# A change to a kernel

A Trainium2 kernel in raw Bass. Each change is traced through the code before it is run; then its result is given, and at the end why.

## The inputs

The reference program's inputs, by name, type and shape:

~~~text
x: float32 [64, 128, 128]
adj: float32 [128, 128]
L0_gnn_Wg0: float32 [128, 128]
L0_gnn_bg0: float32 [128]
L0_gnn_Wg1: float32 [128, 128]
L0_gnn_bg1: float32 [128]
L0_gnn_Wih: float32 [4, 512, 128]
L0_gnn_Whh: float32 [4, 512, 128]
L0_gnn_bih: float32 [4, 512]
L0_gnn_bhh: float32 [4, 512]
L1_gnn_W: float32 [128, 384]
~~~

## The kernel

This version passes the check below.

~~~python
from contextlib import ExitStack
import concourse.bass as bass
from concourse import mybir
class Turn:
    def __init__(self, number, register=None, stride=0):
        self.number, self.register, self.stride = number, register, stride
    def times(self, per, plus=0):
        fixed = self.number * per + plus
        return fixed if self.register is None else self.register * (self.stride * per) + fixed
    def ring(self, size, later=0):
        return (self.number + later) % size
def turns(engine, first, loop_from, loop_to, last, unroll):
    for n in range(first, loop_from):
        yield Turn(n)
    with engine.Fori(0, (loop_to - loop_from + 1) // unroll) as i:
        for u in range(unroll):
            yield Turn(loop_from + u, i, unroll)
    for n in range(loop_to + 1, last + 1):
        yield Turn(n)
class Step:
    def __init__(self, p, k, stream, start, done, forgets):
        self.p, self.k, self.stream, self.start, self.done, self.forgets = p, k, stream, start, done, forgets
        self.first, self.last = k == 0, k == p - 1
def gnn_lstm_attention(nc, x, adj, Wg0, bg0, Wg1, bg1, Wih, Whh, bih, bhh, Wqkv, out):
    F32, F32R = mybir.dt.float32, mybir.dt.float32r
    ALU, ACT, AX_X = mybir.AluOpType, mybir.ActivationFunctionType, mybir.AxisListType.X
    B, T, D = x.shape
    SKIPS = Wih.shape[0]
    HEADS, HD = 4, D // 4
    EPS = 1e-5
    MASKED = -3e38
    GB = 4
    GC = GB * T
    NG = B // GB
    BANK = 512
    GATE_I, GATE_F, GATE_G, GATE_O = range(4)
    FIRST_STEP = (GATE_I, GATE_G, GATE_O)
    LATER_STEP = (GATE_F, GATE_I, GATE_G, GATE_O)
    VW = 64
    TILE_GRAPHS = {1: 4, 2: 8, 3: 8, 4: 16}
    WINDOWS = {p: T // p for p in TILE_GRAPHS}
    COLS = {p: TILE_GRAPHS[p] * WINDOWS[p] for p in TILE_GRAPHS}
    PAIRS = {p: B // (2 * TILE_GRAPHS[p]) for p in TILE_GRAPHS}
    STEPS_BEFORE, FORGETS_BEFORE, total, forgets = {}, {}, 0, 0
    for p in TILE_GRAPHS:
        STEPS_BEFORE[p], FORGETS_BEFORE[p] = total, forgets
        total += PAIRS[p] * 2 * p
        forgets += PAIRS[p] * 2 * (p - 1)
    ALL_STEPS = total
    PAIR_GROUPS = 2 * TILE_GRAPHS[SKIPS] // GB
    WEIGHT_LOADS = 7
    SPARE = 4
    def seen(n):
        return n + SPARE
    ctx = ExitStack()
    with ctx:
        def sb(name, shape, dt=F32):
            return ctx.enter_context(nc.sbuf_tensor(name, shape, dt))
        def sem(name):
            return ctx.enter_context(nc.semaphore(name))
        counters = []
        def counter(name):
            counters.append(sem(name))
            return counters[-1]
        bank = ctx.enter_context(nc.psum_tensor("bank", [128, 8, BANK], F32))
        seq_hi = sb("seq_hi", [D, B * T], F32R)
        seq_lo = sb("seq_lo", [D, B * T], F32R)
        wih_hi = sb("wih_hi", [D, SKIPS, 4 * D], F32R)
        wih_lo = sb("wih_lo", [D, SKIPS, 4 * D], F32R)
        whh_hi = sb("whh_hi", [D, SKIPS - 1, 4 * D], F32R)
        whh_lo = sb("whh_lo", [D, SKIPS - 1, 4 * D], F32R)
        state_hi = sb("state_hi", [D, 2, BANK], F32R)
        state_lo = sb("state_lo", [D, 2, BANK], F32R)
        ident = sb("ident", [128, 128])
        adj_nat = sb("adj_nat", [T, T])
        adj_t = sb("adj_t", [T, T])
        mask = sb("mask", [T, T])
        w0 = sb("w0", [D, D])
        w1 = sb("w1", [D, D])
        wqkv = sb("wqkv", [D, 3 * D])
        b0_rows = sb("b0_rows", [128, D])
        b1_rows = sb("b1_rows", [128, D])
        b0_term = sb("b0_term", [D, T])
        b_in = sb("b_in", [SKIPS * 4, 2, D])
        b_sum = sb("b_sum", [SKIPS * 4, D])
        gate_bias = sb("gate_bias", [D, SKIPS * 4])
        minus_half = sb("minus_half", [128, GB])
        eps = sb("eps", [128, GB])
        early = sb("early", [128, 28 * BANK])
        late = sb("late", [128, 18 * BANK])
        def part(region, at, n):
            return region[:, at * BANK:(at + n) * BANK].rearrange("p (n c) -> p n c", c=BANK)
        x_tile = part(early, 0, 2)
        ax_sb = part(early, 2, 2)
        h0_pre = part(early, 4, 1)
        h0 = part(early, 5, 2)
        u_sb = part(early, 7, 2)
        h1 = part(early, 9, 2)
        w_nat = early[:, 11 * BANK:18 * BANK]
        w_half = part(early, 18, 2)
        gates = late[:, 0:8 * BANK].rearrange("p (s g c) -> p s g c", s=2, g=4)
        cell = part(late, 8, 2)
        kept = part(late, 10, 2)
        added = part(late, 12, 2)
        tanh_cell = part(late, 14, 2)
        state = part(late, 16, 2)
        x_res = part(early, 0, 1)[:, 0]
        h_sum = part(early, 1, 1)[:, 0]
        resid = part(early, 2, 1)[:, 0]
        x1_t = part(early, 3, 1)[:, 0]
        x1 = part(early, 4, 3)
        q_t = part(early, 7, 3)
        v_aug = early[:, 10 * BANK:16 * BANK].rearrange("p (r b h w) -> p r b h w", r=3, b=GB, h=HEADS)
        k_exp = early[:, 16 * BANK:28 * BANK].rearrange("p (r h c) -> p r h c", r=3, h=HEADS)
        masked = part(late, 0, 2)
        prob = part(late, 2, 2)
        prob_t = part(late, 4, 2)
        y = part(late, 6, 3)
        out_tile = part(late, 9, 1)[:, 0]
        attended = part(late, 10, 1)[:, 0].rearrange("p (n c) -> p n c", c=D)
        stats = sb("stats", [128, GB, 6])
        moments = sb("moments", [128, 2, GB, 2])
        var_eps = sb("var_eps", [128, 2, GB])
        rstd = sb("rstd", [128, 2, GB])
        shift = sb("shift", [128, 2, GB])
        neg_max = sb("neg_max", [128, 2, HEADS])
        rec = sb("rec", [128, 2, HEADS])
        AX, H0, U, H1 = range(4)
        GATES_AT = 4
        TRANSPOSES, K_AND_V, Q, SCORES, PROB_T, WEIGHED = 0, 1, 2, 3, 5, 6
        carrier = sem("carrier")
        adj_in = sem("adj_in")
        weights_in = sem("weights_in")
        lstm_in = sem("lstm_in")
        consts_made = sem("consts_made")
        setup_mm = sem("setup_mm")
        setup_out = sem("setup_out")
        mask_made = sem("mask_made")
        bsum_made = sem("bsum_made")
        wt_made = sem("wt_made")
        wt_half = counter("wt_half")
        wt_hi = sem("wt_hi")
        wt_lo = counter("wt_lo")
        x_in = [sem(f"x_in_{n}") for n in "01"]
        ax_made = counter("ax_made")
        ax_out = counter("ax_out")
        h0_made = counter("h0_made")
        h0_biased = counter("h0_biased")
        h0_out = counter("h0_out")
        u_made = counter("u_made")
        u_out = counter("u_out")
        h1_made = counter("h1_made")
        h1_out = counter("h1_out")
        h1_hi = counter("h1_hi")
        h1_lo = counter("h1_lo")
        gate_made = [counter(f"gate_made_{g}") for g in "ifgo"]
        gate_active = [counter(f"gate_active_{g}") for g in "ifgo"]
        term_made = counter("term_made")
        cell_made = counter("cell_made")
        tanh_made = counter("tanh_made")
        state_made = counter("state_made")
        state_hi_made = counter("state_hi_made")
        state_lo_made = counter("state_lo_made")
        ones_made = sem("ones_made")
        res_in = sem("res_in")
        hsum_made = counter("hsum_made")
        ht_made = counter("ht_made")
        resid_made = counter("resid_made")
        bn_made = [counter(f"bn_made_{norm}") for norm in "12"]
        mom_made = [counter(f"mom_made_{norm}") for norm in "12"]
        eps_made = [counter(f"eps_made_{norm}") for norm in "12"]
        rstd_made = [counter(f"rstd_made_{norm}") for norm in "12"]
        shift_made = [counter(f"shift_made_{norm}") for norm in "12"]
        x1_made = counter("x1_made")
        x1t_made = counter("x1t_made")
        x1t_out = counter("x1t_out")
        k_made = counter("k_made")
        k_spread = counter("k_spread")
        q_made = counter("q_made")
        q_out = counter("q_out")
        v_made = counter("v_made")
        v_out = counter("v_out")
        scores_made = counter("scores_made")
        masked_made = counter("masked_made")
        max_made = counter("max_made")
        prob_made = counter("prob_made")
        probt_made = counter("probt_made")
        probt_out = counter("probt_out")
        weighed_made = counter("weighed_made")
        rec_made = counter("rec_made")
        attended_made = counter("attended_made")
        y_made = counter("y_made")
        out_made = counter("out_made")
        stored = counter("stored")
        def graph_turns(engine):
            return turns(engine, 0, 4, NG - 1, NG + 3, 2)
        def attention_turns(engine):
            return turns(engine, 0, 2, NG - 3, NG + 1, 3)
        def exists(turn, back=0):
            return 0 <= turn.number - back < NG
        def slot_exists(g, b, back):
            return 0 <= g.number * GB + b - back < B
        def ring_back(g, b, back):
            n = g.number * GB + b - back
            return (n // GB) % 3, n % GB
        def seq_cols(seq, s):
            p = s.p
            tile = seq[:, bass.ds(s.start, TILE_GRAPHS[p] * T)]
            if p == 1:
                return tile
            if T % p == 0:
                return tile.rearrange("d (w p) -> d w p", p=p)[:, :, s.k]
            return tile.rearrange("d (b t) -> d b t", t=T)[:, :, s.k:s.k + p * (WINDOWS[p] - 1) + 1:p]
        def shaped(ap, p):
            ap = ap[:, 0:COLS[p]]
            return ap if T % p == 0 else ap.rearrange("d (b w) -> d b w", w=WINDOWS[p])
        def first_lstm_step(g):
            return Step(1, 0, g.ring(2), g.times(GC, -4 * GC), g.times(1, -3), None)
        def step_of(p, pair, k, stream):
            width = TILE_GRAPHS[p] * T
            return Step(p, k, stream, pair.times(2 * width, stream * width),
                        pair.times(2 * p, STEPS_BEFORE[p] + 2 * k + stream + 1),
                        pair.times(2 * (p - 1), FORGETS_BEFORE[p] + 2 * (k - 1) + stream + 1))
        def step_before(s, pair):
            if s.stream == 1:
                return step_of(s.p, pair, s.k, 0)
            if not s.first:
                return step_of(s.p, pair, s.k - 1, 1)
            if pair.number > 0:
                return step_of(s.p, Turn(pair.number - 1, pair.register, pair.stride), s.p - 1, 1)
            return step_of(s.p - 1, Turn(PAIRS[s.p - 1] - 1), s.p - 2, 1) if s.p > 2 else None
        def lstm_pairs(engine, p):
            yield Turn(0)
            with engine.Fori(0, PAIRS[p] - 1) as i:
                yield Turn(1, i, 1)
        SLOTS_AFTER = {0: [0], 2: [1], 3: [2, 3], 5: [4], 6: [5, 6, 7]}
        PE_SLOTS_AFTER = {**SLOTS_AFTER, 6: [5, 6], 7: [7]}
        POOL_SLOTS_AFTER = {0: [0], 2: [1], 3: [2, 3, 4], 6: [5, 6, 7, 8]}
        def lstm_phase(engine, lstm_step, attention_slot, slots_after=SLOTS_AFTER):
            for p in range(2, SKIPS):
                for pair in lstm_pairs(engine, p):
                    for k in range(p):
                        for stream in (0, 1):
                            lstm_step(step_of(p, pair, k, stream), pair)
            for pair in (Turn(0), Turn(1)):
                for k in range(SKIPS):
                    for stream in (0, 1):
                        lstm_step(step_of(SKIPS, pair, k, stream), pair)
                        if pair.number == 1:
                            for slot in slots_after.get(2 * k + stream, []):
                                attention_slot(Turn(slot // GB - 2), slot % GB)
        def transfers(turn, later=0):
            return turn.times(8, 8 * later + 16 - 8 * turn.ring(2, later))
        WT = [("ih", 0)] + [(kind, p) for p in range(1, SKIPS) for kind in ("ih", "hh")]
        WT_TURN = {2: (None, 0), NG: (1, 2), NG + 1: (3, 4), NG + 2: (5, 6)}
        WT_BANK = (4, AX, AX, AX, H0, AX, H0)
        def weights_now(turn, late_in_turn):
            n = WT_TURN.get(turn.number, (None, None))[late_in_turn]
            return [] if n is None else [n]
        def matrix_at(n):
            kind, p = WT[n]
            return 4 * (p if kind == "ih" else SKIPS + p - 1)
        def lstm_weights(kind, p):
            return (wih_hi[:, p], wih_lo[:, p]) if kind == "ih" else (whh_hi[:, p - 1], whh_lo[:, p - 1])
        def alone(engine):
            engine.sem_inc(carrier, 1)
        def by_head(ap):
            return ap.rearrange("p (h c) -> p h c", h=HEADS)
        def by_graph(ap):
            return ap.rearrange("p (b c) -> p b c", b=GB)
        def of(n, width=T):
            return slice(n * width, (n + 1) * width)
        block = ctx.enter_context(nc.Block())
        @block.sync
        def _(sp):
            sp.dma_start(adj_nat[:], adj).then_inc(adj_in, 16)
            def load_x(g):
                sp.wait_ge(ax_made, seen(g.times(1, -1)))
                sp.dma_start(by_graph(x_tile[:, g.ring(2)]),
                             x[bass.ds(g.times(GB), GB)].rearrange("b t d -> t b d")).then_inc(x_in[g.ring(2)], 16)
            sp.dma_start(by_graph(x_tile[:, 0]), x[0:GB].rearrange("b t d -> t b d")).then_inc(x_in[0], 16)
            sp.dma_start(w0[:], Wg0).then_inc(weights_in, 16)
            sp.dma_start(b0_rows[:], bg0.rearrange("(o d) -> o d", o=1).broadcast_to([128, D])).then_inc(weights_in, 16)
            sp.dma_start(w1[:], Wg1).then_inc(weights_in, 16)
            sp.dma_start(b1_rows[:], bg1.rearrange("(o d) -> o d", o=1).broadcast_to([128, D])).then_inc(weights_in, 16)
            sp.dma_start(b_in[:, 0], bih.rearrange("p (g k) -> (p g) k", g=4)).then_inc(weights_in, 16)
            sp.dma_start(b_in[:, 1], bhh.rearrange("p (g k) -> (p g) k", g=4)).then_inc(weights_in, 16)
            sp.dma_start(wqkv[:], Wqkv).then_inc(weights_in, 16)
            for s in counters:
                sp.sem_inc(s, SPARE)
            load_x(Turn(1))
            sp.dma_start(w_nat[:, 0:4 * BANK].rearrange("k (n d) -> k n d", d=D),
                         Wih.rearrange("p (g k) d -> k (p g) d", g=4)).then_inc(lstm_in, 16)
            sp.dma_start(w_nat[:, 4 * BANK:7 * BANK].rearrange("k (n d) -> k n d", d=D),
                         Whh[1:SKIPS].rearrange("p (g k) d -> k (p g) d", g=4)).then_inc(lstm_in, 16)
            for g in turns(sp, 2, 2, NG - 1, NG - 1, 2):
                load_x(g)
            sp.wait_ge(h1_lo, seen(NG))
            for g in turns(sp, -2, 2, NG - 3, NG + 1, 3):
                if exists(g, -2):
                    sp.wait_ge(resid_made, seen(g.times(1, 2)))
                    sp.dma_start(by_graph(x_res), x[bass.ds(g.times(GB, 2 * GB), GB)].rearrange("b t d -> t b d")).then_inc(res_in, 16)
                if exists(g, 2):
                    sp.wait_ge(out_made, seen(g.times(1, -1)))
                    sp.dma_start(out[bass.ds(g.times(GB, -2 * GB), GB)].rearrange("b t d -> t b d"),
                                 by_graph(out_tile)).then_inc(stored, 16)
            sp.wait_ge(stored, seen(16 * NG))
        @block.gpsimd
        def _(pool):
            nc.gpsimd.memset(ident[:], 1.0).then_inc(consts_made, 1)
            pool.wait_ge(consts_made, 1)
            nc.gpsimd.affine_select(out=ident[:], in_=ident[:], compare_op=ALU.is_equal, fill=0.0, base=0,
                                    pattern=[[-1, 128]], channel_multiplier=1).then_inc(consts_made, 1)
            nc.gpsimd.memset(eps[:], EPS)
            nc.gpsimd.memset(minus_half[:], -0.5)
            def lstm_step(s, pair=None):
                pool.wait_ge(state_hi_made, seen(s.done))
                alone(pool)
                hi, lo = (seq_cols(seq_hi, s), seq_cols(seq_lo, s)) if s.last else (
                    shaped(state_hi[:, s.stream], s.p), shaped(state_lo[:, s.stream], s.p))
                nc.gpsimd.tensor_tensor(lo, shaped(state[:, s.stream], s.p), hi.bitcast(F32),
                                        ALU.subtract).then_inc(state_lo_made, 1)
                if s.p == SKIPS and pair.number == 0:
                    share = 18 * BANK // (2 * SKIPS)
                    at = 10 * BANK + (2 * s.k + s.stream) * share
                    nc.gpsimd.memset(early[:, at:at + share], 0.0).then_inc(ones_made, 1)
                    if s.last and s.stream == 1:
                        pool.wait_ge(ones_made, 2 * SKIPS)
                        nc.gpsimd.memset(v_aug[:, :, :, :, HD:HD + 1], 1.0).then_inc(ones_made, 1)
            def weights_lo(n):
                hi, lo = lstm_weights(*WT[n])
                pool.wait_ge(wt_hi, n + 1)
                nc.gpsimd.tensor_tensor(lo, w_half[:, n % 2], hi.bitcast(F32), ALU.subtract).then_inc(wt_lo, 1)
            for g in graph_turns(pool):
                for n in weights_now(g, 0):
                    weights_lo(n)
                if exists(g, 3):
                    pool.wait_ge(h1_hi, seen(g.times(1, -2)))
                    alone(pool)
                    cols = bass.ds(g.times(GC, -3 * GC), GC)
                    nc.gpsimd.tensor_tensor(seq_lo[:, cols], h1[:, g.ring(2, -3)],
                                            seq_hi[:, cols].bitcast(F32), ALU.subtract).then_inc(h1_lo, 1)
                for n in weights_now(g, 1):
                    weights_lo(n)
                if exists(g, 4):
                    lstm_step(first_lstm_step(g))
            def inverse_deviation(norm, count):
                pool.wait_ge(mom_made[norm], seen(count))
                nc.gpsimd.tensor_tensor(var_eps[:, norm], moments[:, norm, :, 1], eps[:], ALU.add).then_inc(eps_made[norm], 1)
                pool.wait_ge(eps_made[norm], seen(count))
                nc.gpsimd.tensor_tensor(rstd[:, norm], var_eps[:, norm], minus_half[:], ALU.pow).then_inc(rstd_made[norm], 1)
            def normalize(norm, dst, src, made):
                for b in range(GB):
                    last = nc.gpsimd.tensor_scalar(dst[:, of(b)], src[:, of(b)], rstd[:, norm, b:b + 1],
                                                   shift[:, norm, b:b + 1], ALU.mult, ALU.add)
                last.then_inc(made, 1)
            def attention_slot(g, b):
                if b == 0 and exists(g, -2):
                    if g.number == -2:
                        pool.wait_ge(state_lo_made, seen(STEPS_BEFORE[SKIPS] + 2 * SKIPS))
                    elif g.number == PAIR_GROUPS - 2:
                        pool.wait_ge(state_lo_made, seen(ALL_STEPS))
                    pool.wait_ge(ht_made, seen(g.times(1, 2)))
                    alone(pool)
                    cols = bass.ds(g.times(GC, 2 * GC), GC)
                    nc.gpsimd.tensor_tensor(h_sum, seq_hi[:, cols].bitcast(F32),
                                            seq_lo[:, cols].bitcast(F32), ALU.add).then_inc(hsum_made, 1)
                if b == 1 and exists(g, 2):
                    inverse_deviation(1, g.times(1, -1))
                if b == 2 and exists(g, -2):
                    inverse_deviation(0, g.times(1, 3))
                if slot_exists(g, b, 4):
                    ring, slot = ring_back(g, b, 4)
                    pool.wait_ge(attended_made, seen(g.times(GB, b - 3)))
                    nc.gpsimd.tensor_tensor(y[:, ring, of(slot)], attended[:, b % 2],
                                            x1[:, ring, of(slot)], ALU.add).then_inc(y_made, 1)
                if b == 2 and exists(g, 2):
                    pool.wait_ge(shift_made[1], seen(g.times(1, -1)))
                    pool.wait_ge(stored, seen(g.times(16, -32)))
                    alone(pool)
                    normalize(1, out_tile, y[:, g.ring(3, -2)], out_made)
                if b == 3 and exists(g, -2):
                    pool.wait_ge(shift_made[0], seen(g.times(1, 3)))
                    pool.wait_ge(x1t_made, seen(g.times(1, 0)))
                    if g.number >= 1:
                        pool.wait_ge(y_made, seen(g.times(GB, 0)))
                    alone(pool)
                    normalize(0, x1[:, g.ring(3, 2)], resid, x1_made)
            lstm_phase(pool, lstm_step, attention_slot, POOL_SLOTS_AFTER)
            for g in attention_turns(pool):
                for b in range(1 if g.number == 0 else 0, GB):
                    attention_slot(g, b)
        @block.scalar
        def _(act):
            def activate(s, gate):
                act.wait_ge(gate_made[gate], seen(s.forgets if gate == GATE_F else s.done))
                n = (s.p - 1) * 4 + gate
                nc.scalar.activation(gates[:, s.stream, gate, 0:COLS[s.p]], bank[:, GATES_AT + gate, 0:COLS[s.p]],
                                     ACT.Tanh, bias=gate_bias[:, n:n + 1],
                                     scale=1.0 if gate == GATE_G else 0.5).then_inc(gate_active[gate], 1)
            def tanh_of_cell(s):
                act.wait_ge(cell_made, seen(s.done))
                nc.scalar.activation(tanh_cell[:, s.stream, 0:COLS[s.p]], cell[:, s.stream, 0:COLS[s.p]],
                                     ACT.Tanh, scale=0.5).then_inc(tanh_made, 1)
            def activate_gates(s, before=None):
                if before and not s.first:
                    tanh_of_cell(before)
                for n, gate in enumerate(FIRST_STEP if s.first else LATER_STEP):
                    if gate == GATE_O:
                        act.wait_ge(state_made, seen(s.done - 2))
                    activate(s, gate)
                    if before and s.first and n == 1 - s.stream:
                        tanh_of_cell(before)
            def halve_weights(n):
                act.wait_ge(wt_made, n + 1)
                act.wait_ge(wt_lo, seen(n - 1))
                nc.scalar.activation(w_half[:, n % 2], bank[:, WT_BANK[n]], ACT.Copy, scale=0.5).then_inc(wt_half, 1)
            for g in graph_turns(act):
                for n in weights_now(g, 0):
                    halve_weights(n)
                if exists(g):
                    act.wait_ge(ax_made, seen(g.times(1, 1)))
                    act.wait_ge(h0_made, seen(g.times(1, -1)))
                    nc.scalar.activation(ax_sb[:, g.ring(2)], bank[:, AX], ACT.Copy).then_inc(ax_out, 1)
                if exists(g, 1):
                    act.wait_ge(h0_biased, seen(g.times(1, 0)))
                    act.wait_ge(u_made, seen(g.times(1, -2)))
                    nc.scalar.activation(h0[:, g.ring(2, -1)], h0_pre[:, 0], ACT.Relu).then_inc(h0_out, 1)
                if exists(g, 3):
                    act.wait_ge(h1_made, seen(g.times(1, -2)))
                    act.wait_ge(h1_lo, seen(g.times(1, -4)))
                    nc.scalar.activation(h1[:, g.ring(2, -3)], bank[:, H1], ACT.Relu, scale=2.0).then_inc(h1_out, 1)
                for n in weights_now(g, 1):
                    halve_weights(n)
                if g.number == 2:
                    act.wait_ge(setup_out, 3)
                if exists(g, 4):
                    activate_gates(first_lstm_step(g))
                    tanh_of_cell(first_lstm_step(g))
            def attention_slot(g, b):
                if slot_exists(g, b, 1):
                    m = (b - 1) % 2
                    act.wait_ge(max_made, seen(g.times(GB, b)))
                    act.wait_ge(probt_made, seen(g.times(GB, b - 2)))
                    for h in range(HEADS):
                        last = nc.scalar.activation(by_head(prob[:, m])[:, h], by_head(masked[:, m])[:, h],
                                                    ACT.Exp, bias=neg_max[:, m, h:h + 1])
                    last.then_inc(prob_made, 1)
                if slot_exists(g, b, 2):
                    m = b % 2
                    act.wait_ge(probt_made, seen(g.times(GB, b - 1)))
                    act.wait_ge(weighed_made, seen(g.times(GB, b - 3)))
                    nc.scalar.activation(prob_t[:, m], bank[:, PROB_T], ACT.Copy).then_inc(probt_out, 1)
                if b == 0 and exists(g, -1):
                    act.wait_ge(x1t_made, seen(g.times(1, 2)))
                    act.wait_ge(v_made, seen(g.times(1, 1)))
                    nc.scalar.activation(x1_t, bank[:, TRANSPOSES], ACT.Copy).then_inc(x1t_out, 1)
                if b == 2 and exists(g, -1):
                    nxt = g.ring(3, 1)
                    act.wait_ge(k_made, seen(g.times(1, 2)))
                    if g.number >= 2:
                        act.wait_ge(scores_made, seen(g.times(GB, -4)))
                    act.wait_ge(ones_made, 2 * SKIPS + 1)
                    for h in range(HEADS):
                        rows = of(h, HD)
                        last = nc.scalar.activation(k_exp[rows, nxt, h], bank[rows, K_AND_V], ACT.Copy)
                    last.then_inc(k_spread, 1)
                    act.wait_ge(q_made, seen(g.times(1, 2)))
                    nc.scalar.activation(q_t[:, nxt], bank[:, Q], ACT.Copy, scale=HD ** -0.5).then_inc(q_out, 1)
            def lstm_step(s, pair):
                if s.p < SKIPS or pair.number == 0 or s.first and s.stream == 0:
                    activate_gates(s, step_before(s, pair))
                else:
                    activate_gates(s)
                if s.p == SKIPS and pair.number == 1:
                    tanh_of_cell(s)
            lstm_phase(act, lstm_step, attention_slot)
            for g in attention_turns(act):
                for b in range(GB):
                    attention_slot(g, b)
        @block.vector
        def _(dve):
            def rows_of(p_ap, n):
                return p_ap.rearrange("p (o c) -> p o c", o=1).broadcast_to([128, n, p_ap.shape[1]])
            dve.wait_ge(setup_mm, 1)
            nc.vector.tensor_copy(adj_t[:], bank[:, 4, 0:T]).then_inc(setup_out, 1)
            dve.wait_ge(adj_in, 16)
            nc.vector.tensor_scalar(mask[:], adj_nat[:], 0.0, MASKED, ALU.is_equal, ALU.mult).then_inc(mask_made, 1)
            dve.wait_ge(weights_in, 16 * WEIGHT_LOADS)
            nc.vector.tensor_tensor(b_sum[:], b_in[:, 0], b_in[:, 1], ALU.add).then_inc(bsum_made, 1)
            dve.wait_ge(setup_mm, 2)
            nc.vector.tensor_copy(b0_term[:], bank[:, 5, 0:T]).then_inc(setup_out, 1)
            dve.wait_ge(setup_mm, 3)
            by_gate = bank[:, 6, 0:SKIPS * 4].rearrange("u (p g) -> u p g", g=4)
            to_gate = gate_bias[:].rearrange("u (p g) -> u p g", g=4)
            nc.vector.tensor_scalar(to_gate[:, :, GATE_I:GATE_G], by_gate[:, :, GATE_I:GATE_G], 0.5, None, ALU.mult)
            nc.vector.tensor_copy(to_gate[:, :, GATE_G], by_gate[:, :, GATE_G])
            nc.vector.tensor_scalar(to_gate[:, :, GATE_O], by_gate[:, :, GATE_O], 0.5, None, ALU.mult).then_inc(setup_out, 1)
            dve.wait_ge(mask_made, 1)
            dve.wait_ge(setup_out, 2)
            def cell_of(s):
                stream, c = s.stream, COLS[s.p]
                new = cell[:, stream, 0:c] if s.first else added[:, stream, 0:c]
                if not s.first:
                    dve.wait_ge(gate_active[GATE_F], seen(s.forgets))
                    nc.vector.scalar_tensor_tensor(kept[:, stream, 0:c], gates[:, stream, GATE_F, 0:c], 1.0,
                                                   cell[:, stream, 0:c], ALU.add, ALU.mult)
                dve.wait_ge(gate_active[GATE_I], seen(s.done))
                dve.wait_ge(gate_active[GATE_G], seen(s.done))
                nc.vector.scalar_tensor_tensor(new, gates[:, stream, GATE_I, 0:c], 1.0, gates[:, stream, GATE_G, 0:c],
                                               ALU.add, ALU.mult).then_inc(cell_made if s.first else term_made, 1)
                if not s.first:
                    dve.wait_ge(term_made, seen(s.forgets))
                    nc.vector.scalar_tensor_tensor(cell[:, stream, 0:c], kept[:, stream, 0:c], 0.5,
                                                   added[:, stream, 0:c], ALU.mult, ALU.add).then_inc(cell_made, 1)
            def state_of(s):
                stream, c = s.stream, COLS[s.p]
                dve.wait_ge(gate_active[GATE_O], seen(s.done))
                dve.wait_ge(tanh_made, seen(s.done))
                dve.wait_ge(state_lo_made, seen(s.done - 2))
                nc.vector.scalar_tensor_tensor(state[:, stream, 0:c], gates[:, stream, GATE_O, 0:c], 1.0,
                                               tanh_cell[:, stream, 0:c], ALU.add, ALU.mult).then_inc(state_made, 1)
                dve.wait_ge(state_made, seen(s.done))
                alone(dve)
                into = seq_cols(seq_hi, s) if s.last else shaped(state_hi[:, stream], s.p)
                nc.vector.tensor_copy(into, shaped(state[:, stream], s.p)).then_inc(state_hi_made, 1)
            def lstm_step(s, pair):
                cell_of(s)
                if s.first and s.stream == 0 and step_before(s, pair):
                    state_of(step_before(s, pair))
                if not (s.last and s.stream == 1) or s.p == SKIPS and pair.number == 1:
                    state_of(s)
            def weights_hi(n):
                dve.wait_ge(wt_half, seen(n + 1))
                nc.vector.tensor_copy(lstm_weights(*WT[n])[0], w_half[:, n % 2]).then_inc(wt_hi, 1)
            for g in graph_turns(dve):
                for n in weights_now(g, 0):
                    weights_hi(n)
                if exists(g, 1):
                    dve.wait_ge(h0_made, seen(g.times(1, 0)))
                    dve.wait_ge(h0_out, seen(g.times(1, -1)))
                    nc.vector.tensor_tensor(by_graph(h0_pre[:, 0]), by_graph(bank[:, H0]), rows_of(b0_term[:], GB),
                                            ALU.add).then_inc(h0_biased, 1)
                if exists(g, 2):
                    dve.wait_ge(u_made, seen(g.times(1, -1)))
                    dve.wait_ge(h1_made, seen(g.times(1, -3)))
                    nc.vector.tensor_tensor(by_graph(u_sb[:, g.ring(2, -2)]), by_graph(bank[:, U]), rows_of(b1_rows[:], GB),
                                            ALU.add).then_inc(u_out, 1)
                if exists(g, 3):
                    dve.wait_ge(h1_out, seen(g.times(1, -2)))
                    alone(dve)
                    nc.vector.tensor_copy(seq_hi[:, bass.ds(g.times(GC, -3 * GC), GC)],
                                          h1[:, g.ring(2, -3)]).then_inc(h1_hi, 1)
                for n in weights_now(g, 1):
                    weights_hi(n)
                if exists(g, 4):
                    cell_of(first_lstm_step(g))
                    state_of(first_lstm_step(g))
            def moments_of(norm, src, count):
                for b in range(GB):
                    last = nc.vector.bn_stats(stats[:, b], src[:, of(b)])
                last.then_inc(bn_made[norm], 1)
                dve.wait_ge(bn_made[norm], seen(count))
                alone(dve)
                for b in range(GB):
                    last = nc.vector.bn_aggr(moments[:, norm, b], stats[:, b])
                last.then_inc(mom_made[norm], 1)
            def shift_of(norm, count):
                dve.wait_ge(rstd_made[norm], seen(count))
                nc.vector.scalar_tensor_tensor(shift[:, norm], moments[:, norm, :, 0], -1.0, rstd[:, norm],
                                               ALU.mult, ALU.mult).then_inc(shift_made[norm], 1)
            def attention_slot(g, b):
                if b == 3 and exists(g, -2):
                    shift_of(0, g.times(1, 3))
                if slot_exists(g, b, 4):
                    m, done = b % 2, g.times(GB, b - 3)
                    dve.wait_ge(weighed_made, seen(done))
                    weighed = bank[:, WEIGHED + m, 0:HEADS * VW].rearrange("p (h w) -> p h w", h=HEADS)
                    nc.vector.reciprocal(rec[:, m], weighed[:, :, HD]).then_inc(rec_made, 1)
                    dve.wait_ge(rec_made, seen(done))
                    dve.wait_ge(y_made, seen(g.times(GB, b - 5)))
                    nc.vector.tensor_tensor(attended[:, m].rearrange("p (h w) -> p h w", h=HEADS),
                                            weighed[:, :, 0:HD],
                                            rec[:, m].rearrange("p (h o) -> p h o", o=1).broadcast_to([128, HEADS, HD]),
                                            ALU.mult).then_inc(attended_made, 1)
                if slot_exists(g, b, 0):
                    m = b % 2
                    dve.wait_ge(scores_made, seen(g.times(GB, b + 1)))
                    dve.wait_ge(prob_made, seen(g.times(GB, b - 1)))
                    nc.vector.tensor_tensor(by_head(masked[:, m]), by_head(bank[:, SCORES + m]),
                                            rows_of(mask[:], HEADS), ALU.add).then_inc(masked_made, 1)
                    dve.wait_ge(masked_made, seen(g.times(GB, b + 1)))
                    nc.vector.tensor_reduce(neg_max[:, m], by_head(masked[:, m]), AX_X, ALU.max,
                                            negate=True).then_inc(max_made, 1)
                if b == 0 and exists(g, 2):
                    dve.wait_ge(y_made, seen(g.times(GB, -GB)))
                    moments_of(1, y[:, g.ring(3, -2)], g.times(1, -1))
                if b == 1 and exists(g, -2):
                    dve.wait_ge(ht_made, seen(g.times(1, 3)))
                    dve.wait_ge(res_in, g.times(16, 48))
                    dve.wait_ge(x1_made, seen(g.times(1, 2)))
                    nc.vector.scalar_tensor_tensor(resid, bank[:, TRANSPOSES], 0.5, x_res,
                                                   ALU.mult, ALU.add).then_inc(resid_made, 1)
                    dve.wait_ge(resid_made, seen(g.times(1, 3)))
                    moments_of(0, resid, g.times(1, 3))
                if b == 2 and exists(g, 2):
                    shift_of(1, g.times(1, -1))
                if b == 0 and exists(g):
                    dve.wait_ge(v_made, seen(g.times(1, 1)))
                    dve.wait_ge(ones_made, 2 * SKIPS + 1)
                    if g.number >= 1:
                        dve.wait_ge(weighed_made, seen(g.times(GB, -8)))
                    nc.vector.tensor_copy(v_aug[:, g.ring(3), :, :, 0:HD].rearrange("p b h w -> p (b h) w"),
                                          bank[:, K_AND_V].rearrange("p (n w) -> p n w", w=HD)).then_inc(v_out, 1)
            lstm_phase(dve, lstm_step, attention_slot)
            for g in attention_turns(dve):
                for b in range(GB):
                    attention_slot(g, b)
        @block.tensor
        def _(pe):
            pe.wait_ge(consts_made, 2)
            pe.wait_ge(adj_in, 16)
            nc.tensor.transpose(bank[:, 4, 0:T], adj_nat[:], ident[:]).then_inc(setup_mm, 1)
            def per_graph(out_bank, stationary, moving, made):
                for b in range(GB):
                    last = nc.tensor.matmul(bank[:, out_bank, of(b)], stationary[:, of(b)], moving, start=True, stop=True)
                last.then_inc(made, 1)
            def product(dst, hi, lo, x_hi, x_lo, start, stop, x_lo_made=None):
                nc.tensor.matmul(dst, hi, x_hi, start=start, stop=False)
                nc.tensor.matmul(dst, lo, x_hi, start=False, stop=False)
                if x_lo_made:
                    pe.wait_ge(*x_lo_made)
                return nc.tensor.matmul(dst, hi, x_lo, start=False, stop=stop)
            def lstm_step(s, pair=None):
                order = FIRST_STEP if s.first else LATER_STEP
                lo_made = None
                if s.first:
                    if s.p == 1:
                        pe.wait_ge(h1_hi, seen(s.done))
                        lo_made = h1_lo, seen(s.done)
                    elif s.p == 2:
                        pe.wait_ge(wt_lo, seen(len(WT)))
                        pe.wait_ge(state_lo_made, seen(pair.times(4, 2 * s.stream + 2)))
                    elif s.p == 3:
                        pe.wait_ge(state_lo_made, seen(pair.times(4, STEPS_BEFORE[2] + 3 + s.stream)))
                    else:
                        pe.wait_ge(state_lo_made, seen(pair.times(12, STEPS_BEFORE[3] + 6 + 6 * s.stream)))
                for gate in order:
                    pe.wait_ge(gate_active[gate], seen((s.forgets if gate == GATE_F else s.done) - 1))
                    last = product(shaped(bank[:, GATES_AT + gate], s.p), wih_hi[:, s.p - 1, of(gate, D)],
                                   wih_lo[:, s.p - 1, of(gate, D)], seq_cols(seq_hi, s), seq_cols(seq_lo, s),
                                   True, s.first, lo_made if gate == order[0] else None)
                    if s.first:
                        last.then_inc(gate_made[gate], 1)
                if not s.first:
                    pe.wait_ge(state_hi_made, seen(s.done - 2))
                    lo_made = state_lo_made, seen(s.done - 2)
                    for gate in order:
                        product(shaped(bank[:, GATES_AT + gate], s.p), whh_hi[:, s.p - 2, of(gate, D)],
                                whh_lo[:, s.p - 2, of(gate, D)], shaped(state_hi[:, s.stream], s.p),
                                shaped(state_lo[:, s.stream], s.p), False, True,
                                lo_made if gate == order[0] else None).then_inc(gate_made[gate], 1)
            def transpose_weights(n):
                pe.wait_ge(lstm_in, 32)
                if n == 0:
                    pe.wait_ge(setup_out, 1)
                elif WT_BANK[n] in WT_BANK[:n]:
                    pe.wait_ge(wt_half, seen(max(m for m in range(n) if WT_BANK[m] == WT_BANK[n]) + 1))
                elif WT_BANK[n] == AX:
                    pe.wait_ge(ax_out, seen(NG))
                else:
                    pe.wait_ge(h0_biased, seen(NG))
                for gate in range(4):
                    last = nc.tensor.transpose(bank[:, WT_BANK[n], of(gate, D)],
                                               w_nat[:, of(matrix_at(n) + gate, D)], ident[:])
                last.then_inc(wt_made, 1)
            for g in graph_turns(pe):
                for n in weights_now(g, 0):
                    transpose_weights(n)
                if exists(g):
                    if g.number == 0:
                        pe.wait_ge(setup_out, 1)
                    pe.wait_ge(x_in[g.ring(2)], transfers(g))
                    pe.wait_ge(ax_out, seen(g.times(1, 0)))
                    per_graph(AX, x_tile[:, g.ring(2)], adj_t[:], ax_made)
                if g.number == 0:
                    pe.wait_ge(weights_in, 16 * WEIGHT_LOADS)
                    nc.tensor.matmul(bank[:, 5, 0:T], b0_rows[:], adj_t[:], start=True, stop=True).then_inc(setup_mm, 1)
                    pe.wait_ge(bsum_made, 1)
                    nc.tensor.transpose(bank[:, 6, 0:SKIPS * 4], b_sum[:], ident[0:SKIPS * 4, 0:SKIPS * 4]).then_inc(setup_mm, 1)
                if exists(g, 1):
                    pe.wait_ge(ax_out, seen(g.times(1, 0)))
                    pe.wait_ge(h0_biased, seen(g.times(1, -1)))
                    nc.tensor.matmul(bank[:, H0], w0[:], ax_sb[:, g.ring(2, -1)], start=True, stop=True).then_inc(h0_made, 1)
                if exists(g, 2):
                    pe.wait_ge(h0_out, seen(g.times(1, -1)))
                    pe.wait_ge(u_out, seen(g.times(1, -2)))
                    per_graph(U, h0[:, g.ring(2, -2)], w1[:], u_made)
                if exists(g, 3):
                    pe.wait_ge(u_out, seen(g.times(1, -2)))
                    pe.wait_ge(h1_out, seen(g.times(1, -3)))
                    per_graph(H1, u_sb[:, g.ring(2, -3)], adj_t[:], h1_made)
                for n in weights_now(g, 1):
                    transpose_weights(n)
                if exists(g, 4):
                    if g.number == 4:
                        pe.wait_ge(wt_lo, seen(1))
                        pe.wait_ge(setup_out, 3)
                    lstm_step(first_lstm_step(g))
            def attention_slot(g, b):
                if slot_exists(g, b, 0):
                    m, now = b % 2, g.ring(3)
                    if b == 0:
                        pe.wait_ge(k_spread, seen(g.times(1, 1)))
                        pe.wait_ge(q_out, seen(g.times(1, 1)))
                    if g.number == 0 and b == 1:
                        pe.wait_ge(gate_active[GATE_O], seen(ALL_STEPS))
                    pe.wait_ge(masked_made, seen(g.times(GB, b - 1)))
                    nc.tensor.matmul(by_head(bank[:, SCORES + m]), q_t[:, now, of(b)],
                                     k_exp[:, now, :, of(b)], start=True, stop=True).then_inc(scores_made, 1)
                if slot_exists(g, b, 2):
                    m = b % 2
                    pe.wait_ge(prob_made, seen(g.times(GB, b - 1)))
                    pe.wait_ge(probt_out, seen(g.times(GB, b - 2)))
                    for h in range(HEADS):
                        last = nc.tensor.transpose(by_head(bank[:, PROB_T])[:, h], by_head(prob[:, m])[:, h], ident[:])
                    last.then_inc(probt_made, 1)
                if b == 0 and exists(g, -1):
                    pe.wait_ge(x1_made, seen(g.times(1, 2)))
                    pe.wait_ge(resid_made, seen(g.times(1, 2)))
                    for n in range(GB):
                        last = nc.tensor.transpose(bank[:, TRANSPOSES, of(n)], x1[:, g.ring(3, 1), of(n)], ident[:])
                    last.then_inc(x1t_made, 1)
                if b == 1 and exists(g, -2):
                    pe.wait_ge(hsum_made, seen(g.times(1, 3)))
                    pe.wait_ge(x1t_out, seen(g.times(1, 2)))
                    for n in range(GB):
                        last = nc.tensor.transpose(bank[:, TRANSPOSES, of(n)], h_sum[:, of(n)], ident[:])
                    last.then_inc(ht_made, 1)
                if slot_exists(g, b, 3):
                    ring, slot = ring_back(g, b, 3)
                    m = (b - 3) % 2
                    pe.wait_ge(probt_out, seen(g.times(GB, b - 2)))
                    if slot == 0:
                        pe.wait_ge(v_out, seen(g.times(1, 1)))
                    pe.wait_ge(attended_made, seen(g.times(GB, b - 4)))
                    for h in range(HEADS):
                        nc_last = nc.tensor.matmul(bank[:, WEIGHED + m, of(h, VW)], by_head(prob_t[:, m])[:, h],
                                                   v_aug[:, ring, slot, h], start=True, stop=True)
                    nc_last.then_inc(weighed_made, 1)
                if b == 1 and exists(g, -1):
                    pe.wait_ge(x1t_out, seen(g.times(1, 2)))
                    pe.wait_ge(v_out, seen(g.times(1, 1)))
                    nc.tensor.matmul(bank[:, K_AND_V], wqkv[:, of(1, D)], x1_t, start=True, stop=True).then_inc(k_made, 1)
                    pe.wait_ge(q_out, seen(g.times(1, 1)))
                    nc.tensor.matmul(bank[:, Q], wqkv[:, of(0, D)], x1_t, start=True, stop=True).then_inc(q_made, 1)
                if b == 3 and exists(g, -1):
                    pe.wait_ge(k_spread, seen(g.times(1, 2)))
                    per_graph(K_AND_V, x1_t, wqkv[:, of(2, D)], v_made)
            lstm_phase(pe, lstm_step, attention_slot, PE_SLOTS_AFTER)
            for g in attention_turns(pe):
                for b in range(GB):
                    attention_slot(g, b)
_INS = ["x", "adj", "L0_gnn_Wg0", "L0_gnn_bg0", "L0_gnn_Wg1", "L0_gnn_bg1", "L0_gnn_Wih", "L0_gnn_Whh",
        "L0_gnn_bih", "L0_gnn_bhh", "L1_gnn_W"]
def kernel(**inputs):
    import numpy as _np
    import concourse.bacc as _bacc
    from concourse import mybir as _mybir
    from concourse.bass_utils import run_bass_kernel_spmd as _run
    nc = _bacc.Bacc("TRN2", target_bir_lowering=False, num_devices=1)
    arrays, args = {}, []
    for name in _INS:
        a = _np.ascontiguousarray(inputs[name])
        arrays[f"in_{name}"] = a
        args.append(nc.dram_tensor(f"in_{name}", a.shape, _mybir.dt.from_np(a.dtype), kind="ExternalInput").ap())
    out = nc.dram_tensor("out_x", inputs["x"].shape, _mybir.dt.from_np(_np.dtype("float32")), kind="ExternalOutput").ap()
    gnn_lstm_attention(nc, *args, out)
    r = _run(nc, [arrays], core_ids=[0])
    return r.results[0]["out_x"]
~~~

## The check

Each version is built for the chip and then run in the instruction-level simulator with its race detector on. The run must end, and the outputs must be finite and agree with the reference within bounds. A version can fail by a data race, a semaphore race, a deadlock, NaN or inf, wrong values, a read of memory that it has not written, or a refusal by the build. The simulator fills memory that was never written with NaN and refuses most reads of bytes that still belong to an earlier tile. The race detector takes semaphore waits and drains, with what follows from them, as order. Queue order serves between TensorE's matmuls and transposes, except in the row-tile case below; on another engine it does not order a compute instruction's write after an earlier compute instruction's read, whatever the distance. It also counts as data races, when nothing orders them, two engines on one PSUM bank and 32-partition quadrant, reads included; two matmuls from different row tiles of one tiling mode into one bank and quadrant; and two Pool instructions in which different Q7 cores both read or both write the same 16 partitions, the cores being counted from each operand's start partition. A wait on an engine's compute instruction covers its earlier compute instructions. Most reads of SBUF or PSUM bytes last written under another tensor's name are refused, padding included.

## Change 1, to the kernel above

~~~diff
--- before.py
+++ after.py
@@ -314,13 +314,15 @@
             nc.gpsimd.memset(eps[:], EPS)
             nc.gpsimd.memset(minus_half[:], -0.5)
             def lstm_step(s, pair=None):
-                pool.wait_ge(state_hi_made, seen(s.done))
-                alone(pool)
-                hi, lo = (seq_cols(seq_hi, s), seq_cols(seq_lo, s)) if s.last else (
-                    shaped(state_hi[:, s.stream], s.p), shaped(state_lo[:, s.stream], s.p))
-                nc.gpsimd.tensor_tensor(lo, shaped(state[:, s.stream], s.p), hi.bitcast(F32),
+                if s.p == 1:
+                    pool.wait_ge(state_hi_made, seen(s.done))
+                    alone(pool)
+                    hi, lo = (seq_cols(seq_hi, s), seq_cols(seq_lo, s)) if s.last else (
+                        shaped(state_hi[:, s.stream], s.p), shaped(state_lo[:, s.stream], s.p))
+                    nc.gpsimd.tensor_tensor(lo, shaped(state[:, s.stream], s.p), hi.bitcast(F32),
                                         ALU.subtract).then_inc(state_lo_made, 1)
                 if s.p == SKIPS and pair.number == 0:
+                    pool.wait_ge(wt_lo, seen(len(WT)))
                     share = 18 * BANK // (2 * SKIPS)
                     at = 10 * BANK + (2 * s.k + s.stream) * share
                     nc.gpsimd.memset(early[:, at:at + share], 0.0).then_inc(ones_made, 1)
@@ -524,6 +526,12 @@
                 alone(dve)
                 into = seq_cols(seq_hi, s) if s.last else shaped(state_hi[:, stream], s.p)
                 nc.vector.tensor_copy(into, shaped(state[:, stream], s.p)).then_inc(state_hi_made, 1)
+                if s.p > 1:
+                    dve.wait_ge(state_hi_made, seen(s.done))
+                    alone(dve)
+                    lo = seq_cols(seq_lo, s) if s.last else shaped(state_lo[:, stream], s.p)
+                    nc.vector.tensor_tensor(lo, shaped(state[:, stream], s.p), into.bitcast(F32),
+                                            ALU.subtract).then_inc(state_lo_made, 1)
             def lstm_step(s, pair):
                 cell_of(s)
                 if s.first and s.stream == 0 and step_before(s, pair):
~~~

### Trace

1. The diff, hunk by hunk.
 - Pool `lstm_step`: the `state_hi_made` wait, the carrier increment and the subtraction into `state_lo`/`seq_lo`, with its `state_lo_made` increment, now run only for `s.p == 1`.
 - Pool zero fill: adds `pool.wait_ge(wt_lo, seen(len(WT)))` before the memsets of `early[:, 10*BANK...]`.
 - DVE `state_of`: for `s.p > 1` adds a wait on `state_hi_made` for `s.done`, a carrier increment, a subtraction from `state[:, stream]` and `into` to `lo`, and an increment of `state_lo_made`.

2. Operand legality of the DVE subtraction. Both inputs are SBUF tensors that start at partition 0, so the quadrant hang named in the Trainium skill's VectorE page does not arise. The output is an F32R SBUF tensor, as on Pool. `into.bitcast(F32)` has the form of the old `hi.bitcast(F32)`. The input `state` is ordered by `dve.wait_ge(state_made, seen(s.done))` and `into` by the new `state_hi_made` wait, so the same-engine read-after-write hazard of that page is met. This closes.

3. Is the zero fill still ordered after the earlier users of `early`? The region is banks 10 to 28: the second `h1` slot (bank 10), `w_nat` (11 to 17), `w_half` (18, 19), and nothing earlier above that. The wait needs wt_lo = 7 + 4 = 11, which is Pool's own `weights_lo(6)`. That runs in turn NG+2 late, after the `h1_lo` subtraction for graph group NG-1 in the same turn, so every Pool read of `h1` is covered. `weights_lo(6)` waited on `wt_hi` 7, whose DVE copy waited on `wt_half`, whose ACT read waited on `wt_made`. That chain covers PE's reads of `w_nat`, DVE's and ACT's accesses to `w_half`, and DVE's `h1` read, which Pool also reaches through `h1_hi`. The suspicion closes at the added wait.

4. Pool's loops for p = 2 and p = 3 now have bodies without instructions. `lstm_pairs` still opens `engine.Fori`, and the body only forms `Step` expressions. Nothing printed makes an empty loop illegal.

5. Is `seq_lo` safe from PE when DVE writes it on a last step? For `s.last`, DVE passes `gate_active[GATE_O]` for `s.done`, which follows `gate_made`, incremented by the last `hh` product of that gate. PE's `seq_lo` products for the step come earlier in PE's order. MATMULs complete in program order by the TensorE page. This closes. For `state_lo[:, stream]`, the readers are step `done`'s `hh` products or, on a first step, which has none, those of earlier steps in PE's order, done before its `gate_active`, so the overwrite is ordered too.

6. Who increments `state_lo_made` now? SP adds 4, Pool adds one for each of the NG first-phase steps (`first_lstm_step`, done 1 to NG, as `g.times(1, -3)` at turns 4 to NG+3), and DVE adds one for done NG+1 onward. STEPS_BEFORE[2] = PAIRS[1]*2 = B/4 = NG, so the numbering joins exactly. Before the change, Pool made all of them after SP's 4. The question is whether Pool's increment NG is ordered before DVE's first, for done NG+1.

7. What does DVE wait on before that increment? Step NG+1 is p = 2, pair 0, k = 0, stream 0.
 - `dve.wait_ge(state_lo_made, seen(s.done - 2))` asks for NG-1 + 4. It covers Pool's steps up to NG-1, not NG.
 - `gate_active` leads back through ACT to PE. PE's first step for `s.p == 2` waits on `wt_lo` seen(7) and on `state_lo_made` seen(2).
 - Pool's `weights_lo(6)` is in turn NG+2 before that turn's `lstm_step` (done NG-1), and step NG comes in turn NG+3. So `wt_lo` says nothing of Pool's step NG.
 - ACT waits on `gate_made`, `state_made`, `cell_made`; none is Pool's.
 - The new `state_hi_made` wait is for DVE's own copy.
 Pool's step NG waits on `state_hi_made` NG, which orders it after DVE's step NG, but nothing leads back from it to DVE.

8. Could another chain do it? Pool's later increments before the attention slots are `ones_made`, and its first consumers on other engines are the attention-side ACT and DVE waits for 2*SKIPS+1 = 9, far later. `hsum_made` is later still. No printed line orders Pool's increment NG before DVE's increment NG+1.

9. Which wait does that reach? DVE step NG+2 is p = 2, k = 0, stream 1. Its `state_of` waits for `state_lo_made` >= NG + 4. With Pool's step NG delayed, the count stands at NG-1+4, DVE's own increment for NG+1 raises it to NG+4, and the wait passes. With Pool on time, the count is one higher. So the wait does not need Pool's increment NG.

10. What did that wait protect? Step NG is group NG-1 on stream `g.ring(2)`. B is a multiple of 32, since PAIRS[4] = B/32, so NG is even and NG-1 is odd: stream 1. Pool's step NG reads `state[:, 1]`, and DVE's step NG+2 writes `state[:, 1]`. In the bad order this is also an unordered write after a read.

11. The next reader: PE's step NG+3 (p = 2, k = 1, stream 0) waits for `lo_made` NG+1 + 4. That can be NG from Pool plus one from DVE, or NG-1 from Pool plus two from DVE. Here two different increments can meet one wait. A data error at `state_lo[:, 0]` is not the danger here, since DVE's own step NG+1 is among them in both mixes.

12. Does a later wait repair it? For p = 2 pair 0 the PE waits are seen(2) and seen(4), which Pool's early increments met. Pool waits on `state_lo_made` only in the attention slots. The handover at NG therefore has no order. SP's extra 4 is a different matter: it is an old fixed offset present in every count, and does not separate Pool from DVE.

13. Deadlock is not expected: DVE's wait for done-2 needs only its own earlier increments and Pool's NG, and all are made. In ordinary timing Pool's subtraction ends long before the LSTM step NG+2, so values would be right in the run. The failure is one of order, visible to the detector.

14. Weighing. The zero fill and the new DVE reads are ordered. The fault is the change of incrementer on `state_lo_made`: DVE's increment NG+1 is unordered with Pool's NG, and the wait of step NG+2 can be met without Pool's. The data race on `state[:, 1]` follows from that wait and comes after it, so the semaphore race is met first. The forecast is a semaphore race, with a data race as the second candidate.

Verdict before the run: it fails with a semaphore race (chance of passing: 8 in 100).

### Result

The version failed with a data race.

~~~text
RaceCondition: Single-core race (core 0)
WRITE(late) without proper synchronization with prior op READ(late) which is Pool instruction #48, but this WRITE is only synchronized with Pool instructions through #47.
Prior Instruction I-339 :  PL TensorTensor out=[dt.float32r@seq_lo_set+7680:[[8192, 128], [1, 512]]] in=[dt.float32@late_set+8704:[[9216, 128], [1, 512]], dt.float32@seq_hi_set+7680:[[8192, 128], [1, 512]]] op=AluOpType.subtract  update:S[state_lo_made]++1
Current Instruction I-1870 : DVE TensorScalarPtr wait:S[state_lo_made]>=20 out=[dt.float32@late_set+8704:[[9216, 128], [1, 512]]] in=[dt.float32@late_set+3584:[[9216, 128], [1, 512]], 1, dt.float32@late_set+7680:[[9216, 128], [1, 512]]] op0=AluOpType.add reverse0=False op1=AluOpType.mult reverse1=False apply_transpose=False is_tensor_scalar_addr=False is_scalar_tensor_tensor=True is_tensor_tensor_scan=False negate_second_output=False  update:S[state_made]++1
~~~

## Trying a fix

Step 10 found this. Pool #48, I-339 on `state_lo_made`, is step NG = 16 (`seq_lo` column 7680 = 15 * 512) and reads `state[:, 1]` at 8704; DVE I-1870, step 18, overwrites it after a wait for 20. DVE must wait for `seen(NG)` before its first own increment.

~~~diff
--- before.py
+++ after.py
@@ -621,4 +621,5 @@
                     nc.vector.tensor_copy(v_aug[:, g.ring(3), :, :, 0:HD].rearrange("p b h w -> p (b h) w"),
                                           bank[:, K_AND_V].rearrange("p (n w) -> p n w", w=HD)).then_inc(v_out, 1)
+            dve.wait_ge(state_lo_made, seen(NG))
             lstm_phase(dve, lstm_step, attention_slot)
             for g in attention_turns(dve):
~~~

The count can reach 20 at the new wait only through all sixteen Pool increments, so every DVE increment and the write of `state[:, 1]` come after Pool's last read. Later waits on `state_lo_made` then count increments in one order. Pool's step 16 needs only `state_hi_made` 16, made by DVE before the new wait, so no cycle arises. The remaining risk is an ordering that Pool's removed LSTM waits used to supply; the `wt_lo`, `ones_made` and `state_lo_made` waits appear to cover it. Chance of passing: 90 in 100.

The patched version passed the check.

The run confirms that the added wait closes the race and that the check meets no second fault behind it; the patched version was not run on a chip. It cures the fault and keeps the change whole. It gives up the overlap of DVE's `cell_of` and state work for step NG+1 with Pool's last subtraction. "DVE must wait for `seen(NG)` before its first own increment" is too strong: `seen(NG + 1)` after that increment, but before the write of `state[:, 1]` and DVE's second increment, also needs Pool's last; that form was not run.

## Why change 1 failed

A count orders a waiter after another engine's work only if it cannot be reached without that engine's increment, or the increment of an engine that had waited for that work. In the passing kernel Pool made every step's increment after reading `state`, so `dve.wait_ge(state_lo_made, seen(s.done - 2))` proved that Pool's read for step `done - 2` had ended.

The missing order is real on a chip: the Trainium skill's architecture page calls unsynchronised concurrent access a real hazard. Whether Pool would ever be late enough is not run.

The trace in hindsight. Steps 7, 9 and 10 reached the cause and the exact pair: `state[:, 1]`, read by Pool's step NG and written by DVE's step NG+2. Step 14 lost the forecast with "The data race on `state[:, 1]` follows from that wait and comes after it, so the semaphore race is met first". The wait and the write are one instruction, as the message prints it; before it DVE has waited for `tanh_made` of step NG+2, which follows DVE's own increment NG+1 through `cell_made`, so that increment is always in the count and the wait is not met by either of two.

Step 12 was right to set SP's 4 apart. DVE's wait in step 1 is for `seen(-1)` = 3, which only SP's increment can meet, and Pool's first increment follows it through `state_hi_made`, so that mix is ordered and says nothing about an unordered one. Step 10, however, already had an unordered write after a read under the check's stated rule. The ambiguity of step 11 is a true weakness, but no run reports it as a semaphore race. The patched version keeps both incrementers and puts all of Pool's increments before DVE's first, so the ambiguity is gone there.

The remaining counts hold: 7 + 4 = 11 for `wt_lo`, and `STEPS_BEFORE[2]` = NG.

To carry over. When a change hands a counter's increments from one engine to another midway, subtract from each wait near the handover those increments of the new engine that can come before the old engine's last, and see which of the old engine's reads and writes are left uncovered. If the waiter already knows of the new engine's increments that meet its wait, as DVE does here through `tanh_made`, and the waiting instruction, or one that relies on its wait, overwrites what such a read takes, or reads or overwrites what such a write leaves, rank the data race at least level with a semaphore race.
